# A change to a kernel

A Trainium2 kernel in raw Bass. Each change is traced through the code before it is run; then its result is given, and at the end why.

## The inputs

From the reference program:

~~~python
kernel_name = 'mk_xattn_ffn_d4_seqx_r8_b044a9'
~~~

The reference program's inputs, by name, type and shape:

~~~text
x: float32 [16, 128, 128]
ctx_512: float32 [16, 77, 64]
L0_xattn_Wq: float32 [128, 128]
L0_xattn_bq: float32 [128]
L0_xattn_Wk: float32 [64, 128]
L0_xattn_bk: float32 [128]
L0_xattn_Wv: float32 [64, 128]
L0_xattn_bv: float32 [128]
L0_xattn_Wo: float32 [128, 128]
L0_xattn_bo: float32 [128]
L0_ffn_wr: float32 [128, 8]
L0_ffn_br: float32 [8]
L0_ffn_w1: float32 [8, 128, 512]
L0_ffn_b1: float32 [8, 512]
L0_ffn_w2: float32 [8, 512, 128]
L0_ffn_b2: float32 [8, 128]
L1_xattn_Wq: float32 [128, 1024]
L1_xattn_Wk: float32 [64, 1024]
L1_xattn_Wv: float32 [64, 1024]
L1_xattn_Wo: float32 [1024, 128]
L1_xattn_bo: float32 [128]
L1_ffn_w1: float32 [128, 512]
L1_ffn_b1: float32 [512]
L1_ffn_w2: float32 [512, 128]
L1_ffn_b2: float32 [128]
L2_xattn_ln1_g: float32 [128]
L2_xattn_ln1_b: float32 [128]
L2_xattn_ln2_g: float32 [128]
L2_xattn_ln2_b: float32 [128]
L2_xattn_a1_wq: float32 [16, 128, 32]
L2_xattn_a1_wk: float32 [16, 128, 32]
L2_xattn_a1_wv: float32 [16, 128, 32]
L2_xattn_a1_li1_w: float32 [512, 128]
L2_xattn_a1_li1_b: float32 [128]
L2_xattn_a1_lnx_g: float32 [128]
L2_xattn_a1_lnx_b: float32 [128]
L2_xattn_a1_lny_g: float32 [128]
L2_xattn_a1_lny_b: float32 [128]
L2_xattn_a1_ln3_g: float32 [128]
L2_xattn_a1_ln3_b: float32 [128]
L2_xattn_a1_li2_w: float32 [128, 512]
L2_xattn_a1_li2_b: float32 [512]
L2_xattn_a1_li3_w: float32 [512, 128]
L2_xattn_a1_li3_b: float32 [128]
L2_xattn_a2_wq: float32 [16, 128, 32]
L2_xattn_a2_wk: float32 [16, 64, 32]
L2_xattn_a2_wv: float32 [16, 64, 32]
L2_xattn_a2_li1_w: float32 [512, 128]
L2_xattn_a2_li1_b: float32 [128]
L2_xattn_a2_lnx_g: float32 [128]
L2_xattn_a2_lnx_b: float32 [128]
L2_xattn_a2_lny_g: float32 [64]
L2_xattn_a2_lny_b: float32 [64]
L2_xattn_a2_ln3_g: float32 [128]
L2_xattn_a2_ln3_b: float32 [128]
L2_xattn_a2_li2_w: float32 [128, 512]
L2_xattn_a2_li2_b: float32 [512]
L2_xattn_a2_li3_w: float32 [512, 128]
L2_xattn_a2_li3_b: float32 [128]
L2_ffn_rw1: float32 [128, 128]
L2_ffn_rb1: float32 [128]
L2_ffn_rw2: float32 [128, 8]
L2_ffn_rb2: float32 [8]
L2_ffn_we1: float32 [8, 128, 512]
L2_ffn_be1: float32 [8, 512]
L2_ffn_we2: float32 [8, 512, 128]
L2_ffn_be2: float32 [8, 128]
L3_xattn_Wq: float32 [128, 128]
L3_xattn_Wkv: float32 [256, 64]
L3_xattn_Wo: float32 [128, 128]
L3_ffn_W1: float32 [8, 128, 512]
L3_ffn_W2: float32 [8, 512, 128]
L3_ffn_Wg: float32 [128, 8]
L3_ffn_bg: float32 [8]
~~~

## The kernel

This version passes the check below. Parts that the changes do not touch are left out, as marked.

~~~python
import concourse.bass as bass
import concourse.mybir as mybir
from contextlib import ExitStack
F32 = mybir.dt.float32
BF16 = mybir.dt.bfloat16
U32 = mybir.dt.uint32
ALU = mybir.AluOpType
ACT = mybir.ActivationFunctionType
AX = mybir.AxisListType
B, S, D = 16, 128, 128
CT, CD = 77, 64
CP = 80
H = 16
E, F = 8, 512
FC = F // 128
GB = 4
NG = B // GB
GT = GB * S
BANK = 512
LN_EPS = 1e-5
ROUND8 = 1.5 * 2.0 ** 15
# ... lines 22 to 27 stand in the diff
    at, out = 0, {}
    for name, n in entries:
# ... lines 30 to 56 left out
HALVES = 2
HB = B // HALVES
# ... lines 59 to 66 left out
def group(g):
    return slice(GB * g, GB * g + GB)
# ... lines 69 to 76 left out
    def wait_ge(self, sem, value):
        if self.seen.get(sem.num, 0) < value:
            self.seen[sem.num] = value
            self.engine.wait_ge(sem, value)
# ... lines 81 to 83 left out
    def one(self):
        self.n += 1
        return 1
# ... lines 87 to 91 left out
class Trunk:
    def __init__(self, nc, es, x_in, ctx_in, weights_in, pairs_in, cols_in, wide_in, bias_in, x_out):
# ... lines 94 to 98 left out
        def sem(name):
            return es.enter_context(nc.semaphore(name))
# ... lines 101 to 129 left out
        self.ended = sb("ended", [128, 1], F32)
        self.row_index = sb("row_index", [128, 2, B], U32)
# ... lines 132 to 142 left out
        self.base = self.carve(BASE_AT, 2048).rearrange("p (b d) -> p b d", b=B)
        self.tmp = [self.carve(TMP_AT + 256 * i, 256, BF16) for i in range(2)]
        self.ctx_raw = self.carve(0, B * 2 * CD).rearrange("p (b r c) -> p b r c", b=B, r=2)
        self.pairs_raw = self.carve(PAIRS_AT, N_FIRST_PAIRS)[0:2, :]
# ... lines 147 to 169 stand in the diff
        self.filled, self.scored = sem("filled"), sem("scored")
# ... lines 171 to 181 left out
        self.base_added, self.routed, self.second_loaded = sem("base_added"), sem("routed"), sem("second_loaded")
        self.chosen_set, self.indexed = sem("chosen_set"), sem("indexed")
# ... lines 184 to 193 left out
        self.shift_ready, self.tokens_normed = sem("shift_ready"), sem("tokens_normed")
# ... lines 195 to 197 left out
        self.p_masked, self.w_split, self.shifted = sem("p_masked"), sem("w_split"), sem("shifted")
# ... lines 199 to 205 stand in the diff
            step = STAGE if name in WEIGHTS_IN else MOE_STAGE
            for a in range(0, self.WT[name][1], step):
                self.chunks.append((name, a, min(step, self.WT[name][1] - a)))
            self.w_last[name] = len(self.chunks)
# ... lines 210 to 214 left out
    def carve(self, at, n, dt=F32):
        v = self.area[:, at:at + n]
        return v if dt == F32 else v.bitcast(dt)
# ... lines 218 to 234 left out
        p, c, at = a // (E * F), a // (E * D) % FC, a % (E * D)
# ... lines 236 to 246 left out
    def emptied_at(self, key):
        t = self.turn[key]
        return self.emptied[t % 4], t // 4 + 1
# ... lines 250 to 253 left out
AREA = 24928
# ... lines 255 to 268 left out
OWN_AT = RT_AT + 2 * 512
PW_AT = HL_AT + 2 * 1024
PAIRS_AT = OWN_AT + 2 * HB * D
LATE_ROWS_AT = {1: OWN_AT + 2 * HB * D + 320, 2: OWN_AT + 2 * HB * D}
# ... lines 273 to 275 left out
class Normed:
    def __init__(self, src, dst, gain, shift, number, twice=False, also=None, stored=False):
        self.src, self.dst, self.twice, self.also, self.stored, self.number = src, dst, twice, also, stored, number
        self.gain, self.shift = (v.unsqueeze(1).broadcast_to([128, GB, D]) for v in (gain, shift))
        self.steps = 3
    def group(self, g):
        return self.dst[:, group(g), :]
class Attention:
    def __init__(self, K, name, number, hd, residual, gain=None, bias=None, keys_from_x=False, bo=None, context=None,
                 prepare=None, late=None, affine0=0, splits=None):
        self.affine0 = affine0
        self.name, self.number, self.hd, self.residual, self.gain, self.bias = name, number, hd, residual, gain, bias
        self.keys_from_x, self.bo = keys_from_x, bo
        self.prepare, self.late = prepare, late
# ... lines 290 to 293 left out
        self.rows = 64 if hd == 64 else 32
        self.tiles = tiles = H * self.rows // 128
# ... lines 296 to 385 left out
class Dense:
    KEYS, QUERIES = (128, 96), (0, 64)
    def __init__(self, K, name, number, order, residual, bq=None, bk=None, bv=None, bo=None, late=None, splits=0):
        self.name, self.number, self.order, self.residual, self.late = name, number, order, residual, late
        self.then = None
# ... lines 391 to 395 left out
        at = [0]
# ... lines 397 to 418 left out
    def finished(self, b, slots):
        g, rest = divmod(b - 2 * GB - slots, GB)
        return g if g >= 0 and rest == 0 else None
# ... lines 422 to 428 left out
        at = (2 * (b % GB) + half) * DENSE_HALF + 72 * tile
# ... lines 430 to 433 left out
    def __init__(self, K, name, wname, act_fn, source, accumulate, b1, b2, gain=None, pwl=False, add_source=False,
                 base_loaded=False, split0=0, affine0=0):
        self.split0, self.affine0 = split0, affine0
        self.then = None
        self.name, self.wname, self.act_fn, self.source, self.accumulate = name, wname, act_fn, source, accumulate
# ... lines 439 to 450 left out
class Routed:
    def __init__(self, K, name, number, tile0, act_fn, wr, br, router_hidden, k, home, b1=None, b2=None, add_normed=False,
                 context_too=False):
        self.name, self.number, self.tile0, self.act_fn = name, number, tile0, act_fn
        self.wr, self.br, self.router_hidden, self.k = K.wd(wr), K.wd(br), router_hidden, k
        self.b1, self.b2, self.add_normed, self.context_too = b1, b2, add_normed, context_too
        self.NT = NT = sorted_tiles(k)
        self.chunks, self.where = [], {}
        for half in range(HALVES):
            for a in range(0, NT, GB):
                m = min(GB, NT - a)
# ... lines 462 to 470 stand in the diff
        self.tiles = [K.carve(at, NT * D).rearrange("p (t d) -> p t d", d=D)
                      for at in (AREA - D - NT * D, LATE_ROWS_AT[k])]
        self.then = None
# ... lines 474 to 484 left out
        def small(n, dt=F32):
            at = small_at[0]
            words = n if dt != BF16 else (n + 1) // 2
            small_at[0] = at + -(-words // 4) * 4
            assert small_at[0] <= AREA - D - NT * D
            return K.carve(at, words, dt)[:, 0:n]
# ... lines 491 to 493 left out
        self.rows_f = [small(B) for _ in range(k)]
        self.sums = [[small(4 + E) for _ in range(4)] for _ in range(HALVES)]
        self.first_tile = small(E)
        self.tile_no_u, self.tile_no = small(NT, U32), small(NT)
# ... lines 498 to 503 stand in the diff
            assert ctx_at + B * 2 * CD <= HF_AT and tmp_at + GB * CT <= LATE_ROWS_AT[k]
            self.raw = K.carve(ctx_at, B * 2 * CD).rearrange("p (b r c) -> p b r c", b=B, r=2)
            self.ctx_tmp = [K.carve(tmp_at + GB * CT // 2 * i, GB * CT // 2, BF16) for i in range(2)]
        self.chunk_loads = {}
    def tokens(self, g):
        return self.normed[g // (NG // HALVES)][:, GB * (g % (NG // HALVES)):GB * (g % (NG // HALVES)) + GB, :]
    def rows(self, n):
        half, _, m = self.chunks[n]
        at = self.in_half(n).start
        return self.tiles[half][:, at:at + m, :]
# ... lines 514 to 518 left out
        return sum(m for _, _, m in self.chunks[:n])
    def in_half(self, n):
        half, a, m = self.chunks[n]
        return slice(a - self.NT * half, a - self.NT * half + m)
# ... lines 523 to 527 left out
def tensor_program(K, pe):
    sem = Waiter(pe)
    turns, fills, scored, hidden_n, contracted = Tally(), Tally(), Tally(), Tally(), Tally()
    xn, stages = Tally(), Tally()
# ... lines 532 to 535 left out
    def take(*key):
        t = turns.n
        turns.one()
        K.turn[key] = t
        sem.wait_ge(K.emptied[t % 4], t // 4)
        return K.work[t % 4]
    def filled(ins, *key):
        ins.then_inc(K.filled, fills.one())
        K.fill[key] = fills.n
    def products(out, terms):
        for i, (lhsT, rhs) in enumerate(terms):
            ins = pe.matmul(out, lhsT, rhs, start=i == 0, stop=i == len(terms) - 1)
        return ins
    def turn_group(key, src, ready, normed):
        bank = take(*key)
# ... lines 551 to 558 left out
        bank = take(*key)
# ... lines 560 to 569 left out
    def attention(A):
# ... lines 571 to 582 left out
        def project(g, kind, tile):
# ... lines 584 to 587 left out
            if kind == "q":
# ... lines 589 to 592 left out
                terms = three(high[:, c], low[:, c], K.xT_hi[:, xs], K.xT_lo[:, xs])
# ... lines 594 to 726 left out
            sem.wait_ge(*K.emptied_at((name, "sum", b)))
# ... lines 728 to 763 left out
        before, after = A.first_jobs()
        if (A.begun or A.prepare is not None):
            tokens_turned_for(A, 0)
        for kind, tile in before:
# ... lines 768 to 773 left out
        for kind, tile in after:
# ... lines 775 to 814 left out
    def dense(A):
# ... lines 816 to 885 left out
        def outputs(b):
# ... lines 887 to 891 left out
            for half in range(2):
                n = 2 * b + half
                sem.wait_ge(K.exp_done, A.half0 + n + 1)
                terms = []
# ... lines 896 to 909 left out
        def out_project(b):
            bank = take(name, "out", b)
            sem.wait_ge(*K.emptied_at((name, "t", b)))
            terms = [(A.OT[:, 0], A.ow[0]), (A.OT[:, 1], A.ow[0]), (A.OT[:, 0], A.ow[1])]
# ... lines 914 to 922 left out
        for b in range(B + 4):
# ... lines 924 to 934 left out
            if 0 <= b - 1 < B:
# ... lines 936 to 944 stand in the diff
                if b % GB == 1:
# ... lines 946 to 949 left out
                if b % GB == 3:
                    queries_rows(ahead, (2, 3))
# ... lines 952 to 961 stand in the diff
        begin()
        def hidden(g, columns):
            xs = g % 2
            for c in columns:
# ... lines 966 to 968 left out
                if N.gain is None:
                    sem.wait_ge(*K.emptied_at((name, "x", g)))
                else:
                    sem.wait_ge(K.affine_split, N.affine0 + g + 1)
                terms = three(N.w1[0][:, a:a + 128], N.w1[1][:, a:a + 128], K.xT_hi[:, xs], K.xT_lo[:, xs])
# ... lines 974 to 976 left out
        def contract(g):
# ... lines 978 to 984 left out
            for j in range(GB):
                terms = []
# ... lines 987 to 1005 left out
        for half in range(HALVES if N.then is not None else 0):
            for r in (2 * half, 2 * half + 1):
# ... lines 1008 to 1013 stand in the diff
        end()
    def tokens_turned(R, g):
        turn_group((R.name, "x", g), R.tokens(g), NG * R.number + g + 1, K.tokens_normed)
    def router_hidden(R, g):
        bank = take(R.name, "rh", g)
        sem.wait_ge(*K.emptied_at((R.name, "x", g)))
        filled(products(bank, [(K.wd(R.router_hidden[0]), K.xT[:, g % 2])]), R.name, "rh", g)
    def logits(R, g):
        src, key = K.xT[:, g % 2], (R.name, "x", g)
        if R.router_hidden is not None:
            src, key = R.RT[g % 2], (R.name, "rh", g)
        bank = take(R.name, "logits", g)
        sem.wait_ge(K.load_wide, 16)
        sem.wait_ge(*K.emptied_at(key))
# ... lines 1028 to 1030 left out
    def sort_half(R, half):
        c0 = E * HB * half
        bank = take(R.name, "sort", half)
        sem.wait_ge(K.chosen_set, NG * R.number + NG // HALVES * (half + 1))
        sem.wait_ge(K.sort_ready, R.number + 1)
        pe.matmul(bank[:, 0:HB * E], R.earlier, R.chosen[:, c0:c0 + HB * E], start=True, stop=False,
                  skip_group_check=True)
        for shift in range(1, HB + 1):
# ... lines 1039 to 1051 stand in the diff
        at_w = []
        def load_experts(half):
            sem.wait_ge(K.experts_w, HALVES * R.number + half + 1)
            _, values = K.nc.values_load_multi_w_load_instructions(
# ... lines 1056 to 1058 left out
        def hidden(tile):
# ... lines 1060 to 1062 left out
            sem.wait_ge(*K.emptied_at((name, "tiles", n_chunk)))
# ... lines 1064 to 1071 left out
        bank_of = {}
# ... lines 1073 to 1092 left out
        for tile in range(HALVES * NT + 2):
            if R.k == 1 and tile == 1:
                tokens_turned(R, 3)
            if R.k == 1 and tile == 2:
# ... lines 1097 to 1102 stand in the diff
                hidden(tile)
                n, j = R.where[tile]
                if j == 1 and n + 1 < len(R.chunks):
# ... lines 1106 to 1108 left out
            _, turned = R.context_steps(tile)
# ... lines 1110 to 1125 left out
def scalar_program(K, act):
    sem = Waiter(act)
    hi, w_copies, exps, activated, stages = Tally(), Tally(), Tally(), Tally(), Tally()
# ... lines 1129 to 1143 left out
    def copy_hi(out, bank, key, bias=None):
# ... lines 1145 to 1155 left out
    def bank_of(key):
        return K.work[K.turn[key] % 4]
    def normed(name, src, g, turn="x", behind=None):
# ... lines 1159 to 1175 left out
    def layer_tokens(N, g, A=None):
        xs, key = g % 2, (N.name, "x", g)
        bank = bank_of(key)
        before = K.fill[N.name, "h", g - 2, FC - 1] if g >= 2 else 0
# ... lines 1180 to 1204 left out
    def tokens_turned(R, g):
        key = (R.name, "x", g)
        sem.wait_ge(K.filled, K.fill[key])
        if g >= 2:
            sem.wait_ge(K.filled, K.fill[R.last_logits(g - 2)])
        act.activation(K.xT[:, g % 2], bank_of(key), ACT.Copy).then_inc(K.emptied[K.turn[key] % 4], 1)
# ... lines 1211 to 1216 left out
        key = (R.name, "rh", g)
# ... lines 1218 to 1326 left out
        before, after = A.first_jobs()
        group_turned(0)
        for kind, tile in before:
# ... lines 1330 to 1333 left out
        for kind, tile in after:
# ... lines 1335 to 1376 left out
    def dense(A):
# ... lines 1378 to 1467 left out
        for b in range(B + 4):
# ... lines 1469 to 1476 left out
            if b >= 4:
# ... lines 1478 to 1486 stand in the diff
                    normed(name, A.residual, ahead)
# ... lines 1488 to 1495 left out
                    values(ahead)
# ... lines 1497 to 1502 stand in the diff
    def feed_forward(N):
# ... lines 1504 to 1517 left out
        def interpolands_of(g, c):
            n = FC * g + c
            _, knot, y0, y1 = N.PW[n % 4]
# ... lines 1521 to 1579 left out
    def routed(R):
        name, NT = R.name, R.NT
# ... lines 1582 to 1584 left out
        def load_experts(half):
            sem.wait_ge(K.load_bias, 16 * FC * len(EXPERT_BIAS))
            sem.wait_ge(K.experts_b, HALVES * R.number + half + 1)
            _, values = K.nc.values_load_multi_w_load_instructions(
# ... lines 1589 to 1593 left out
            key = (name, "tiles", n)
# ... lines 1595 to 1655 left out
def vector_program(K, dve):
    sem = Waiter(dve)
    hi, norms, stats, affines, stages = Tally(), Tally(), Tally(), Tally(), Tally()
    recips, chain, scaled = Tally(), Tally(), Tally()
    hidden_split, knots, rounded, base_added = Tally(), Tally(), Tally(), Tally()
    chosen_set, indexed, experts_w, experts_b = Tally(), Tally(), Tally(), Tally()
    tiles, own_added, gate_diffs = Tally(), Tally(), Tally()
# ... lines 1663 to 1667 left out
    def bank_of(key):
        return K.work[K.turn[key] % 4]
    def empty(ins, key):
        ins.then_inc(K.emptied[K.turn[key] % 4], 1)
    def chained(ins):
        ins.then_inc(K.routed, chain.one())
        sem.wait_ge(K.routed, chain.n)
    def norm_stats(src, g, parts=slice(0, 128)):
# ... lines 1676 to 1687 left out
    def split_lo(out, bank, high, key, bias=None):
# ... lines 1689 to 1696 left out
        N = A.prepare
# ... lines 1698 to 1709 left out
        xs, key = g % 2, (N.name, "x", g)
# ... lines 1711 to 1720 left out
        for out, (at, n) in [(K.pairs, (0, N_SHARED_PAIRS))] + [(v, PAIRS[name]) for name, v in K.expert_pairs.items()]:
# ... lines 1722 to 1725 left out
        for at, n in ((64, 64), (160, 32)):
            dve.memset(K.bands[:, :, at:at + n], 0.0)
        for at in (0, 32, 128, 192):
# ... lines 1729 to 1764 left out
        number = {}
# ... lines 1766 to 1768 left out
        N = A.prepare
# ... lines 1770 to 1853 left out
        before, after = A.first_jobs()
# ... lines 1855 to 1859 left out
        for kind, tile in before:
# ... lines 1861 to 1864 left out
        for kind, tile in after:
# ... lines 1866 to 1922 left out
    def dense(A):
        name = A.name
        number = {1: second_norm[name]} if A.begun == 2 else {}
# ... lines 1926 to 2004 left out
        for b in range(B + 4):
# ... lines 2006 to 2033 left out
            if done is not None:
# ... lines 2035 to 2045 stand in the diff
        name = N.name
        number, unfinished = {}, []
        begin()
        def source_added(g):
            if N.add_source:
# ... lines 2051 to 2053 left out
                dve.tensor_tensor(acc, acc, N.source[:, group(g), :], ALU.add).then_inc(K.base_added, base_added.one())
                number["added", g] = base_added.n
        def knots_of(g, c):
            n = FC * g + c
            r1, knot, _, _ = N.PW[n % 4]
            sem.wait_ge(*K.emptied_at((name, "h", g, c)))
            dve.tensor_scalar(knot, r1, ROUND8 + 0.125, ROUND2, ALU.subtract, ALU.add).then_inc(K.knots, knots.one())
            sem.wait_ge(K.knots, knots.n)
            dve.scalar_tensor_tensor(N.above[n % 2], knot, ROUND8 - ROUND2, r1, ALU.add, ALU.subtract).then_inc(K.above_knot, 1)
        def interpolate(g, c):
            n = FC * g + c
            _, _, y0, step = N.PW[n % 4]
# ... lines 2066 to 2153 left out
        if N.then is not None:
            for r in (2, 3):
                tokens_stats(N.then, r)
            route(N.then, 0)
            for r in (2, 3):
# ... lines 2159 to 2164 stand in the diff
            gates()
        end()
    def add_own(R, g):
        bs = group(g)
        sem.wait_ge(K.gathered[g], R.gathered)
        if R.k == 1:
            dve.tensor_tensor(K.x[:, bs, :], K.x[:, bs, :], R.own[g][0], ALU.add).then_inc(K.own_added, own_added.one())
            return
        for c in range(R.k):
            if c:
                sem.wait_ge(K.routed, chain.n)
# ... lines 2176 to 2178 left out
            if c < R.k - 1:
                ins.then_inc(K.routed, chain.one())
# ... lines 2181 to 2185 left out
        bs, key = group(g), (R.name, "logits", g)
# ... lines 2187 to 2210 left out
    def gates():
        for g in range(NG):
            RO, sc = (v[:, group(g), :] for v in (K.routing, K.gate_sc))
            dve.tensor_tensor(sc[:, :, 2:3], RO[:, :, E + 1:E + 2], RO[:, :, E:E + 1],
                              ALU.subtract).then_inc(K.gate_diff, gate_diffs.one())
            sem.wait_ge(K.gate_exp, g + 1)
# ... lines 2217 to 2222 stand in the diff
        sums = R.sums[half]
        totals = bank[:, HB * E:HB * E + E]
        n_tiles = sums[0][:, 4:]
        sem.wait_ge(K.filled, K.fill[key])
        sem.wait_ge(K.sort_ready, R.number + 1)
# ... lines 2228 to 2235 left out
        empty(dve.scalar_tensor_tensor(row_h, R.first_tile.unsqueeze(1).broadcast_to([128, HB, E]), float(S),
                                       by_batch(bank[:, 0:HB * E]), ALU.mult, ALU.add), key)
        sem.wait_ge(*K.emptied_at(key))
        for c in range(R.k):
# ... lines 2240 to 2245 stand in the diff
                                  behind[0:1, :].unsqueeze(1).broadcast_to([1, R.NT, E]), ALU.is_ge))
        chained(dve.tensor_reduce(R.tile_expert[0:1, :], v, AX.X, ALU.add))
        chained(dve.tensor_scalar(R.tile_expert[0:1, :], R.tile_expert[0:1, :], E - 1.0, None, ALU.min))
        ht = R.tile_row(half)
        dve.tensor_scalar(R.expert_w[0:1, ht], R.tile_expert[0:1, :], float(D), None,
                          ALU.mult).then_inc(K.experts_w, experts_w.one())
        dve.tensor_copy(R.expert_b[0:1, ht], R.tile_expert[0:1, :]).then_inc(K.experts_b, experts_b.one())
    def routed(R):
        name, NT = R.name, R.NT
        number = {}
        begin()
        def context_stats():
            sem.wait_ge(K.ctx_again, 32)
# ... lines 2259 to 2269 left out
            m, s, key = R.chunks[n][2], n % 2, (name, "tiles", n)
# ... lines 2271 to 2275 left out
        def contract(tile):
            n, j = R.where[tile]
            _, _, m = R.chunks[n]
            if j % 2 == 1 or j == m - 1:
                key, first, m = (name, "y", n, j // 2), j - j % 2, j % 2 + 1
                sem.wait_ge(K.contracted, R.tile0 + tile + 1)
                sem.wait_ge(K.filled, K.fill[name, "tiles", n])
                parts = bank_of(key)[:, 0:2 * D * m].rearrange("p (t h d) -> p t d h", h=2, d=D)
# ... lines 2284 to 2294 left out
        for tile in range(HALVES * NT + 2):
# ... lines 2296 to 2302 left out
            if R.k == 1 and tile == 2:
# ... lines 2304 to 2309 stand in the diff
                add_tokens(tile)
# ... lines 2311 to 2318 left out
            normed, turned = R.context_steps(tile)
# ... lines 2320 to 2339 left out
def gpsimd_program(K, pool):
    sem = Waiter(pool)
    norms, stages, masks, shifted, steps = Tally(), Tally(), Tally(), Tally(), Tally()
# ... lines 2343 to 2346 left out
    def rstd(parts, bs, twice=False):
# ... lines 2348 to 2357 left out
        pool.tensor_tensor(r, r, K.col("half", 0, n)[parts, :], ALU.pow).then_inc(K.rstd_ready, 1)
# ... lines 2359 to 2363 left out
        N = A.prepare
# ... lines 2365 to 2371 left out
        N = A.prepare
# ... lines 2373 to 2376 left out
    def gather(R, g):
        half = g // (NG // HALVES)
        sem.wait_ge(K.results_saved[half], R.saved)
        for c in range(R.k):
            for b in batches_of(g):
                pool.indirect_dma_start(R.own[g][c][:, b % GB, :], None, R.rows_out[half],
                                        bass.IndirectOffsetOnAxis(ap=K.row_index[:, c, b:b + 1], axis=0),
                                        bounds_check=R.NT * S - 1, oob_is_err=False).then_inc(K.gathered[g], 16)
    def start():
        for v in [K.pairs] + list(K.expert_pairs.values()):
# ... lines 2387 to 2393 stand in the diff
    def attention(A):
        begin()
        N = A.prepare
        def exponentials_lo(b, half):
            n = 2 * b + half
            sem.wait_ge(K.exp_done, A.half0 + n + 1)
            pool.tensor_tensor(A.PL[n % 4][0:A.L], A.PF[n % 4][0:A.L, :].rearrange("p (h q) -> p h q", h=8),
                               A.PH[n % 4][0:A.L], ALU.subtract).then_inc(K.p_split, 1)
        def mask(b, half):
# ... lines 2403 to 2406 left out
            pool.affine_select(out=A.PM[n % 4].rearrange("p (h q) -> p h q", h=8),
                               in_=A.PF[n % 4].rearrange("p (h q) -> p h q", h=8), pattern=[[0, 8], [-1, 128]],
                               compare_op=ALU.is_gt, fill=0.0, base=0, channel_multiplier=1).then_inc(K.p_masked, masks.one())
# ... lines 2410 to 2456 left out
    def dense(A):
# ... lines 2458 to 2466 left out
        def late_values_lo(g):
            sem.wait_ge(K.late_values_hi, NG * A.order + g + 1)
            pool.tensor_tensor(A.last_keys(g % 2, 1)[:, :, :, 0:8], A.VT, A.last_keys(g % 2, 0)[:, :, :, 0:8],
                               ALU.subtract).then_inc(K.late_values_lo, 1)
        def exponentials_lo(b, half):
            n = 2 * b + half
            sem.wait_ge(K.exp_done, A.half0 + n + 1)
            pool.tensor_tensor(A.PL[n % 4], A.PF[n % 4], A.PH[n % 4], ALU.subtract).then_inc(K.p_split, 1)
        for b in range(B + 4):
# ... lines 2476 to 2484 left out
                gather(A.late, 3)
# ... lines 2486 to 2500 stand in the diff
            prepare_sort(N.then)
        for g in range(NG + 1):
            if g < NG:
                if g + 2 < NG:
                    rstd(slice(0, 128), group(g + 2))
                for c in range(FC if N.pwl else 0):
                    n = FC * g + c
                    _, _, y0, step = N.PW[n % 4]
                    sem.wait_ge(K.interpolands, n + 1)
                    pool.tensor_tensor(step, step, y0, ALU.subtract).then_inc(K.steps_ready, steps.one())
# ... lines 2511 to 2517 left out
        if N.next is not None:
            prepare(N.next, 2, 0)
            rstd(slice(0, 128), group(0))
            prepare(N.next, 2, 1)
# ... lines 2522 to 2528 stand in the diff
        sem.wait_ge(K.every_set, R.number + 1)
# ... lines 2530 to 2553 stand in the diff
                    gather(R, g)
            if tile % GB == 2:
# ... lines 2556 to 2575 left out
def sync_program(K, sp):
    sem = Waiter(sp)
    loads = Tally()
    def load_weights(up_to):
        while loads.n < up_to:
            n = loads.n
            name, a, m = K.chunks[n]
            if n >= 2:
# ... lines 2584 to 2593 stand in the diff
            load_weights(min(n + 3, end))
    def start():
        sp.dma_start(K.ctx_raw[0:CT, :, 0, :], K.ctx_in.rearrange("b t c -> t b c")).then_inc(K.load_ctx, 16)
        load_weights(1)
        sp.dma_start(K.x[:, 0:4, :], K.x_in[0:4].rearrange("b t d -> t b d")).then_inc(K.load_first, 16)
        load_weights(2)
        sem.wait_ge(K.load_first, 16)
        sp.dma_start(K.x[:, 4:B, :], K.x_in[4:B].rearrange("b t d -> t b d")).then_inc(K.load_x, 16)
        for i, name in enumerate(EXPERT_BIAS):
            for c in range(FC):
                at = E * (FC * i + c)
                sp.dma_start(K.expert_bias[name][c][:, :], K.bias_in[:, at:at + E]).then_inc(K.load_bias, 16)
        for step in range(2):
            prefetch("start", step)
    def attention(A):
        N = A.prepare
# ... lines 2610 to 2616 left out
        if A.folded:
            sem.wait_ge(K.stage_done, 4 * K.number_of(A.name))
            for half in range(2):
                r, other = slice(64 * half, 64 * half + 64), slice(64 - 64 * half, 128 - 64 * half)
                sp.dma_start(A.swapped[r], A.ctx_t[other, :, 0:CT]).then_inc(K.swapped_loaded, 16)
            sp.dma_start(A.context_raw[0:CT], K.ctx_in.rearrange("b t c -> t b c")).then_inc(K.natural_loaded, 16)
# ... lines 2623 to 2627 left out
    def dense(A):
        sem.wait_ge(K.head_rows_set, 4 * (A.order + 1))
# ... lines 2630 to 2639 stand in the diff
            for g in range(NG):
                sem.wait_ge(K.x1_saved[g], 16)
            sp.dma_start(K.base.rearrange("p b d -> p (b d)"), K.x1_dram).then_inc(K.x1_back, 16)
        if N.pwl:
            sem.wait_ge(K.stage_done, 4 * K.number_of(N.name))
            sp.dma_start(N.w2_f32, K.weights_in[N.wname][:, F:2 * F]).then_inc(K.second_loaded, 16)
# ... lines 2646 to 2662 stand in the diff
            if tile >= 2:
                n, j = R.where[tile - 2]
                half, a, m = R.chunks[n]
                if j == m - 1:
# ... lines 2667 to 2674 stand in the diff
    dense(K.L0x)
    routed(K.L0m)
# ... lines 2677 to 2685 left out
    for g in range(NG):
        sem.wait_ge(K.own_added, K.added_after(K.L3m) - NG + g + 1)
        sp.dma_start(K.x_out[GB * g:GB * g + GB].rearrange("b t d -> t b d"),
                     K.x[:, GB * g:GB * g + GB, :]).then_inc(K.store_x, 16)
    sem.wait_ge(K.store_x, 16 * NG)
def layers(K):
    col, wd = K.col, K.wd
    routed = []
    def attention(*args, **fields):
        return Attention(K, *args, **fields)
    def expert_layer(name, *args, **fields):
# ... lines 2697 to 2707 stand in the diff
    K.L0m = expert_layer("L0m", ACT.Gelu, "L0wr", "L0br", None, 1, "w_b", b1="L0b1", b2="L0b2", context_too=True)
    K.L1x = attention("L1x", 1, 64, K.x, bo="L1bo", late=K.L0m, splits=1)
    K.L1x.late_bias = "L1b1"
    K.L1f = FeedForward(K, "L1f", "L1f", None, K.x, K.x, b1="L1b1", b2="L1b2", pwl=True)
    K.L2a1 = attention("L2a1", 2, 32, K.res2, gain=(col("a1xg"), col("a1xb")), bias=(col("a1yg"), col("a1yb")),
                       keys_from_x=True, bo="a1bo",
                       prepare=Normed(K.x, K.res2, wd("ln1g"), wd("ln1b"), 0, twice=True, stored=True))
    K.L2f1 = FeedForward(K, "L2f1", "L2a1", ACT.Gelu, K.res2, K.base, b1="a1b2", b2="a1b3",
                         gain=(col("a13g"), col("a13b")), add_source=True, base_loaded=True, affine0=8)
    K.L2a2 = attention("L2a2", 3, 32, K.res2, gain=(col("a2xg"), col("a2xb")), context=K.ctx2T, bo="a2bo",
                       prepare=Normed(K.base, K.res2, wd("ln2g"), wd("ln2b"), 1, also=K.x), affine0=12)
    K.L2f2 = FeedForward(K, "L2f2", "L2a2", ACT.Gelu, K.res2, K.x, b1="a2b2", b2="a2b3",
                         gain=(col("a23g"), col("a23b")), add_source=True, split0=FC * NG, affine0=16)
    K.L2m = expert_layer("L2m", ACT.Silu, "L2rw2", "L2rb2", ("L2rw1", "L2rb1"), 2, "w_a", b1="L2be1",
                         b2="L2be2", add_normed=True)
# ... lines 2723 to 2731 left out
def trunk_program(nc, x_in, ctx_in, weights_in, pairs_in, cols_in, wide_in, bias_in, x_out):
    es = ExitStack()
    with es:
        K = Trunk(nc, es, x_in, ctx_in, weights_in, pairs_in, cols_in, wide_in, bias_in, x_out)
        layers(K)
        with nc.Block() as block:
            @block.tensor
            def _(e):
                tensor_program(K, e)
            @block.scalar
            def _(e):
                scalar_program(K, e)
            @block.vector
            def _(e):
                vector_program(K, e)
            @block.gpsimd
            def _(e):
                gpsimd_program(K, e)
            @block.sync
            def _(e):
                sync_program(K, e)
def pack(inp):
# ... lines 2754 to 2766 left out
    def chunks(m):
# ... lines 2768 to 2869 left out
~~~

## The check

Each version is built for the chip and then run in the instruction-level simulator with its race detector on. The run must end, and the outputs must be finite and agree with the reference within bounds. A version can fail by a data race, a semaphore race, a deadlock, NaN or inf, wrong values, a read of memory that it has not written, or a refusal by the build. The simulator fills memory that was never written with NaN and refuses most reads of bytes that still belong to an earlier tile.

## Change 1, to the kernel above

~~~diff
--- before.py
+++ after.py
@@ -22,6 +22,7 @@
 ROUND2 = 1.5 * 2.0 ** 21
 LENT_FROM = E * F
 ROUND0 = 2.0 ** 23
+ROUND1 = 1.5 * 2.0 ** 23
 STAGE = 640
 MOE_STAGE = 512
 def table(entries):
@@ -147,23 +148,24 @@
         self.pair_hi = self.carve(AREA - D - (N_FIRST_PAIRS + 1) // 2, (N_FIRST_PAIRS + 1) // 2, BF16)[0:2, 0:N_FIRST_PAIRS]
         self.late_raw, self.late_pairs = self.expert_pairs["L0b2"][0:2, :].bitcast(F32), self.expert_pairs["L0b2"][:, 0:F]
         self.late_hi = self.routing.rearrange("p b n -> p (b n)")[0:2, 128:128 + F // 2].bitcast(BF16)
-        self.zero_row = self.carve(AREA - D, D)
         self.ident = self.wd("ident")
         n_sorted = sorted_tiles(2)
-        self.sorted_in, self.sorted_out = (
-            [nc.dram_tensor(f"sorted_{way}{half}", [n_sorted * S, D], F32, kind="Internal").ap()
-             for half in range(HALVES)] for way in ("in", "out"))
+        self.sorted_out = [nc.dram_tensor(f"sorted_out{half}", [n_sorted * S, D], F32, kind="Internal").ap()
+                           for half in range(HALVES)]
+        self.token_rows = [nc.dram_tensor(f"token_rows{half}", [HB * S, D], F32, kind="Internal").ap()
+                           for half in range(HALVES)]
         self.x1_dram = nc.dram_tensor("x1_dram", [128, B * D], F32, kind="Internal").ap()
         self.load_first, self.load_ident = sem("load_first"), sem("load_ident")
         self.load_pairs = sem("load_pairs")
         self.load_wide = sem("load_wide")
         self.load_x, self.load_small, self.load_ctx = sem("load_x"), sem("load_small"), sem("load_ctx")
         self.load_bias = sem("load_bias")
-        self.ctx_again, self.rows_zeroed, self.store_x = sem("ctx_again"), sem("rows_zeroed"), sem("store_x")
+        self.ctx_again, self.store_x = sem("ctx_again"), sem("store_x")
         self.stage_loaded = [sem(f"stage{i}_loaded") for i in range(2)]
         self.x1_saved, self.x1_back = [sem(f"x1_saved{g}") for g in range(NG)], sem("x1_back")
-        self.scattered = [sem(f"scattered{half}") for half in range(HALVES)]
-        self.tiles_loaded = [sem(f"tiles_loaded{n}") for n in range(HALVES * -(-n_sorted // GB))]
+        self.tokens_stored = [sem(f"tokens_stored{half}") for half in range(HALVES)]
+        self.inverted, self.sources = sem("inverted"), sem("sources")
+        self.tiles_gathered = [sem(f"tiles_gathered{n}") for n in range(HALVES * -(-n_sorted // GB))]
         self.results_saved = [sem(f"results_saved{half}") for half in range(HALVES)]
         self.gathered = [sem(f"gathered{g}") for g in range(NG)]
         self.stage_done = sem("stage_done")
@@ -199,7 +201,7 @@
         self.fourths_set, self.outputs_split = sem("fourths_set"), sem("outputs_split")
         self.steps_ready = sem("steps_ready")
         self.pairs_zeroed = sem("pairs_zeroed")
-        self.zero_set, self.sort_ready, self.every_set = sem("zero_set"), sem("sort_ready"), sem("every_set")
+        self.sort_ready, self.every_set = sem("sort_ready"), sem("every_set")
         self.turn, self.fill = {}, {}
         at, self.chunks, self.w_last = 0, [], {}
         for name in LOADS:
@@ -462,9 +464,7 @@
                 self.where.update({half * NT + a + j: (len(self.chunks), j) for j in range(m)})
                 self.chunks.append((half, half * NT + a, m))
         self.half_chunks = len(self.chunks) // HALVES
-        self.rows_in = [v[0:NT * S, :] for v in K.sorted_in]
         self.rows_out = [v[0:NT * S, :] for v in K.sorted_out]
-        self.in_tiles = [v.rearrange("(t p) d -> p t d", p=S) for v in self.rows_in]
         self.out_tiles = [v.rearrange("(t p) d -> p t d", p=S) for v in self.rows_out]
         self.normed = [K.dest[home][:, half, 512:512 + 2 * HB * D].bitcast(F32).rearrange("p (b d) -> p b d", b=HB)
                        for half in range(HALVES)]
@@ -498,6 +498,21 @@
         self.passed, self.tile_expert = small(NT * E), small(NT)
         self.NT_ROW = -(-NT // 4) * 4
         self.expert_w, self.expert_b = small(HALVES * self.NT_ROW, U32), small(HALVES * self.NT_ROW, U32)
+        self.token_rows = K.token_rows
+        self.counts_u, self.counts = small(S + HB + 1, U32), small(S + HB + 1, BF16)
+        self.at_tile, self.tile_of, self.place_of = small(HB), small(HB, BF16), small(HB, BF16)
+        self.source_f, self.source = small(NT), small(HALVES * NT, U32)
+        n_place, n_ids = HB * S // 2, HB * NT
+        self.at_place, self.ids, self.in_tile = [], [], []
+        for at in (AREA - D - NT * D, LATE_ROWS_AT[k]):
+            self.at_place.append([K.carve(at + n_place * c, n_place, BF16).rearrange("p (b s) -> p b s", b=HB)
+                                  for c in range(k)])
+            at += k * n_place
+            self.ids.append([K.carve(at + n_ids * c, n_ids, BF16).rearrange("p (b n) -> p b n", b=HB) for c in range(k)])
+            at += k * n_ids
+            self.in_tile.append([K.carve(at + n_ids // 2 * c, n_ids // 2, BF16).rearrange("p (b t) -> p b t", b=HB)
+                                 for c in range(k)])
+        assert k * (n_place + n_ids + n_ids // 2) <= NT * D
         self.w1, self.w2 = K.moe_w1, K.moe_w2
         if context_too:
             ctx_at, tmp_at = NT * D, OWN_AT + 2 * HB * D
@@ -936,9 +951,6 @@
                 turn_maxima(b - 1)
             if b < B:
                 row_maxima(b, (2, 3))
-            g = A.finished(b, 1)
-            if g is not None:
-                tokens_turned(A.then, g)
             if ahead < NG:
                 if b % GB == 0:
                     project_keys(ahead)
@@ -952,10 +964,16 @@
                     values(ahead)
             if b >= 4:
                 out_project(b - 4)
+            g = A.finished(b, 1)
+            if g is not None:
+                tokens_turned(A.then, g)
+            g = A.finished(b, 2)
             if g is not None:
                 logits(A.then, g)
-            if b == 14:
+            if b == 15:
                 sort_half(A.then, 0)
+            if b == 16:
+                invert(A.then, 0)
         end()
     def feed_forward(N):
         name = N.name
@@ -1008,6 +1026,8 @@
                 tokens_turned(N.then, r)
             for r in (2 * half, 2 * half + 1):
                 router_hidden(N.then, r)
+            if half == 1:
+                invert(N.then, 0)
             for r in (2 * half, 2 * half + 1):
                 logits(N.then, r)
             sort_half(N.then, half)
@@ -1039,13 +1059,18 @@
             ins = pe.matmul(bank[:, E * shift:E * (HB + 1)], R.every, R.chosen[:, c0:c0 + E * (HB + 1 - shift)],
                             start=False, stop=shift == HB, skip_group_check=True)
         filled(ins, R.name, "sort", half)
+    def invert(R, half):
+        bank = take(R.name, "source", half)
+        sem.wait_ge(K.inverted, R.indexed0 + R.k * half + R.k)
+        terms = [(R.at_place[half][c][:, b, :], R.ids[half][c][:, b, :]) for c in range(R.k) for b in range(HB)]
+        filled(products(bank[:, 0:2 * R.NT], terms), R.name, "source", half)
     def routed(R):
         name, NT = R.name, R.NT
         begin()
         def turn_chunk(n):
             _, _, m = R.chunks[n]
             bank = take(name, "tiles", n)
-            sem.wait_ge(K.tiles_loaded[n], R.chunk_loads[n])
+            sem.wait_ge(K.tiles_gathered[n], R.chunk_loads[n])
             for j in range(m):
                 ins = pe.transpose(bank[:, S * j:S * j + S], R.rows(n)[:, j, :], K.ident)
             filled(ins, name, "tiles", n)
@@ -1097,6 +1122,8 @@
                 logits(R, 3)
             if R.k == 1 and tile == 4:
                 sort_half(R, 1)
+            if tile == 6:
+                invert(R, 1)
             if tile == NT:
                 load_experts(1)
             if tile < HALVES * NT:
@@ -1478,9 +1505,6 @@
                 turn_outputs(b - 4)
             if 0 <= b - 1 < B:
                 turn_maxima(b - 1)
-            g = A.finished(b, 1)
-            if g is not None:
-                tokens_turned(A.then, g)
             if ahead < NG:
                 if b % GB == 0:
                     keys_hi(ahead)
@@ -1497,6 +1521,9 @@
             g = A.finished(b, 0)
             if g is not None:
                 tokens_normed(A.then, g)
+            g = A.finished(b, 1)
+            if g is not None:
+                tokens_turned(A.then, g)
             for n in K.loads_of(name, b):
                 split_weights(n, lent)
         end()
@@ -2035,11 +2062,13 @@
                 shift_of(done, routed_norm[A.then.name, done])
             if b >= 4:
                 out_project(b - 4)
-            g = A.finished(b, 1)
+            g = A.finished(b, 2)
             if g is not None:
                 route(A.then, g)
-            if b == 14:
+            if b == 15:
                 sort_half(A.then, 0)
+            if b == 16:
+                sources(A.then, 0)
         end()
         tokens_stats(A.then, 3)
     def feed_forward(N):
@@ -2159,6 +2188,7 @@
                 shift_of(r, routed_norm[N.then.name, r])
             route(N.then, 1)
             sort_half(N.then, 0)
+            sources(N.then, 0)
             for r in (2, 3):
                 route(N.then, r)
             sort_half(N.then, 1)
@@ -2217,6 +2247,29 @@
             chained(dve.tensor_scalar(sc[:, :, 3:4], sc[:, :, 2:3], 1.0, None, ALU.add))
             chained(dve.reciprocal(sc[:, :, 3:4], sc[:, :, 3:4]))
             chained(dve.tensor_tensor(sc[:, :, 2:3], sc[:, :, 2:3], sc[:, :, 3:4], ALU.mult))
+    def one_hots(R, half, c):
+        rows = R.rows_f[c][:, HB * half:HB * half + HB]
+        in_tile, ids, at_place = R.in_tile[half][c], R.ids[half][c], R.at_place[half][c]
+        if c == half == 0:
+            dve.tensor_copy(R.counts, R.counts_u)
+        chained(dve.tensor_scalar(R.at_tile, rows, 1.0 / S, 0.5 - 0.5 / S, ALU.mult, ALU.subtract))
+        chained(dve.tensor_scalar(R.tile_of, R.at_tile, ROUND1, ROUND1, ALU.add, ALU.subtract))
+        dve.tensor_tensor(in_tile, R.counts[:, 0:R.NT].unsqueeze(1).broadcast_to([128, HB, R.NT]),
+                          R.tile_of.unsqueeze(2).broadcast_to([128, HB, R.NT]), ALU.is_equal)
+        chained(dve.scalar_tensor_tensor(R.place_of, R.tile_of, -float(S), rows, ALU.mult, ALU.add))
+        dve.tensor_tensor(ids[:, :, 0:R.NT], in_tile,
+                          R.counts[:, S:S + HB].unsqueeze(2).broadcast_to([128, HB, R.NT]), ALU.mult)
+        dve.tensor_tensor(ids[:, :, R.NT:2 * R.NT], in_tile,
+                          R.counts[:, S + HB:S + HB + 1].unsqueeze(2).broadcast_to([128, HB, R.NT]), ALU.mult)
+        dve.tensor_tensor(at_place, R.counts[:, 0:S].unsqueeze(1).broadcast_to([128, HB, S]),
+                          R.place_of.unsqueeze(2).broadcast_to([128, HB, S]), ALU.is_equal).then_inc(K.inverted, 1)
+    def sources(R, half):
+        key = (R.name, "source", half)
+        parts = bank_of(key)[:, 0:2 * R.NT].rearrange("p (h t) -> p t h", h=2)
+        sem.wait_ge(K.filled, K.fill[key])
+        empty(dve.tensor_reduce(R.source_f, parts, AX.X, ALU.add), key)
+        sem.wait_ge(*K.emptied_at(key))
+        dve.tensor_copy(R.source[:, R.NT * half:R.NT * half + R.NT], R.source_f).then_inc(K.sources, 1)
     def sort_half(R, half):
         hb, key = slice(HB * half, HB * half + HB), (R.name, "sort", half)
         bank = bank_of(key)
@@ -2240,6 +2293,8 @@
             chained(dve.tensor_tensor(picked_h, row_h, K.routing[:, hb, (2 + c) * E:(3 + c) * E], ALU.mult))
             chained(dve.tensor_reduce(R.rows_f[c][:, hb], picked_h, AX.X, ALU.add))
             dve.tensor_copy(K.row_index[:, c, hb], R.rows_f[c][:, hb]).then_inc(K.indexed, indexed.one())
+        for c in range(R.k):
+            one_hots(R, half, c)
         v = R.passed[0:1, :].rearrange("p (t e) -> p t e", e=E)
         chained(dve.tensor_copy(R.tile_no[0:1, :], R.tile_no_u[0:1, :]))
         chained(dve.tensor_tensor(v, R.tile_no[0:1, :].unsqueeze(2).broadcast_to([1, R.NT, E]),
@@ -2304,6 +2359,8 @@
                 route(R, 3)
             if R.k == 1 and tile == 3:
                 sort_half(R, 1)
+            if tile == 5:
+                sources(R, 1)
             if R.context_too and tile == 10:
                 context_stats()
             if R.add_normed and tile < NG:
@@ -2387,7 +2444,6 @@
             ins = pool.memset(v[:, :].bitcast(F32), 0.0)
         ins.then_inc(K.pairs_zeroed, 1)
         pool.memset(K.ones[:, :], 1.0)
-        pool.memset(K.zero_row, 0.0).then_inc(K.zero_set, 1)
         sem.wait_ge(K.load_small, 16)
         rstd(slice(0, 128), group(0))
         end()
@@ -2486,15 +2542,15 @@
             if 0 <= b - 2 < B:
                 exponentials_lo(b - 2, 0)
                 exponentials_lo(b - 2, 1)
-            if b == 15:
-                scatter(A.then, 0, range(0, 5))
             if b == 16:
-                scatter(A.then, 0, range(5, HB))
+                sorted_tokens(A.then, 0, range(2))
             for n in K.loads_of(A.name, b):
                 split_weights(n)
         sem.wait_ge(K.p_split, A.split0 + 2 * B)
         pool.memset(K.ended[:, :], 0.0).then_inc(K.stage_done, stages.one())
+        sorted_tokens(A.then, 0, range(2, 2 * GB))
         rstd(slice(0, 128), group(3))
+        sorted_tokens(A.then, 0, range(2 * GB, A.then.NT))
     def feed_forward(N):
         begin()
         if N.then is not None:
@@ -2522,7 +2578,9 @@
         if N.then is not None:
             for r in (2, 3):
                 rstd(slice(0, 128), group(r))
-            scatter(N.then, 0, range(HB))
+            pool.memset(K.ended[:, :], 0.0).then_inc(K.stage_done, stages.one())
+            sorted_tokens(N.then, 0, range(N.then.NT))
+            return
         end()
     def prepare_sort(R):
         pool.memset(R.every, 1.0).then_inc(K.every_set, 1)
@@ -2530,24 +2588,27 @@
         pool.affine_select(out=R.earlier, in_=R.every, pattern=[[1, S]], compare_op=ALU.is_gt, fill=0.0, base=0,
                            channel_multiplier=-1)
         pool.iota(R.tile_no_u[0:1, :], pattern=[[1, R.NT]], base=0, channel_multiplier=0)
+        pool.iota(R.counts_u[:, 0:S], pattern=[[1, S]], base=0, channel_multiplier=0)
+        pool.iota(R.counts_u[:, S:S + HB], pattern=[[S, HB]], base=0, channel_multiplier=0)
+        pool.iota(R.counts_u[:, S + HB:S + HB + 1], pattern=[[1, 1]], base=0, channel_multiplier=1)
         for v in R.sums[0] + R.sums[1]:
             ins = pool.memset(v[:, 0:4], 0.0)
         ins.then_inc(K.sort_ready, 1)
-    def scatter(R, half, batches):
-        sem.wait_ge(K.rows_zeroed, 16 * HALVES)
-        sem.wait_ge(K.tokens_normed, NG * R.number + NG // HALVES * (half + 1))
-        for c in range(R.k):
-            sem.wait_ge(K.indexed, R.indexed0 + R.k * half + c + 1)
-            for b in batches:
-                pool.indirect_dma_start(R.rows_in[half], bass.IndirectOffsetOnAxis(
-                    ap=K.row_index[:, c, HB * half + b:HB * half + b + 1], axis=0), R.normed[half][:, b, :], None,
-                    bounds_check=R.NT * S - 1, oob_is_err=False).then_inc(K.scattered[half], 16)
+    def sorted_tokens(R, half, tiles):
+        sem.wait_ge(K.tokens_stored[half], 16 * (NG // HALVES) * (R.number + 1))
+        sem.wait_ge(K.sources, HALVES * R.number + half + 1)
+        for tile in range(R.NT * half + tiles.start, R.NT * half + tiles.stop):
+            n, j = R.where[tile]
+            pool.indirect_dma_start(R.rows(n)[:, j, :], None, R.token_rows[half],
+                                    bass.IndirectOffsetOnAxis(ap=R.source[:, tile:tile + 1], axis=0),
+                                    bounds_check=HB * S - 1, oob_is_err=False).then_inc(K.tiles_gathered[n], 16)
     def routed(R):
         NT = R.NT
         begin()
-        scatter(R, 1, range(HB))
+        sorted_tokens(R, 1, range(2 * GB))
         if R.context_too:
             rstd(slice(0, CT), slice(0, B))
+        sorted_tokens(R, 1, range(2 * GB, NT))
         for tile in range(HALVES * NT + 2):
             if tile == NT + 1:
                 for g in range(NG // HALVES):
@@ -2584,10 +2645,6 @@
                 sem.wait_ge(K.w_split, n - 1)
             sp.dma_start(K.stage[:, n % 2, 0:m], K.weights_in[name][:, a:a + m]).then_inc(K.stage_loaded[n % 2], 16)
             loads.one()
-    def zero_rows(rows):
-        sem.wait_ge(K.zero_set, 1)
-        sp.dma_start(rows.rearrange("(t p) d -> p t d", p=S),
-                     K.zero_row.unsqueeze(1).broadcast_to([128, rows.shape[0] // S, D])).then_inc(K.rows_zeroed, 16)
     def prefetch(stage, step):
         end = K.after_load["L0x"] if stage in ("start", "L0x") else K.after_load[stage]
         for n in K.loads_of(stage, step):
@@ -2630,10 +2687,9 @@
         sp.dma_start(A.KX[1][96:128].rearrange("p t b n -> p (t b n)"),
                      A.KX[0][96:128].rearrange("p t b n -> p (t b n)")).then_inc(K.head_rows_copied, 16)
         for b in range(B + 4):
-            if A.late is None and b in (3, 7):
-                zero_rows(K.sorted_in[b // GB])
             prefetch(A.name, b)
-        load_tiles(A.then, 0)
+            if b == 13:
+                store_tokens(A.then, 0)
     def feed_forward(N):
         if N.base_loaded:
             sem.wait_ge(K.stage_done, 4 * K.number_of(N.name))
@@ -2646,17 +2702,16 @@
         for g in range(NG + 1):
             prefetch(N.name, g)
         if N.then is not None:
-            load_tiles(N.then, 0)
-    def load_tiles(R, half):
-        for n, (h, _, _) in enumerate(R.chunks):
-            if h == half:
-                sem.wait_ge(K.scattered[half], R.scattered)
-                sp.dma_start(R.rows(n), R.in_tiles[half][:, R.in_half(n), :]).then_inc(K.tiles_loaded[n], 16)
+            store_tokens(N.then, 0)
+    def store_tokens(R, half):
+        for g in range(NG // HALVES):
+            sem.wait_ge(K.tokens_normed, NG * R.number + NG // HALVES * half + g + 1)
+            sp.dma_start(R.token_rows[half].rearrange("(b p) d -> p b d", p=S)[:, group(g), :],
+                         R.tokens(NG // HALVES * half + g)).then_inc(K.tokens_stored[half], 16)
     def routed(R):
         NT = R.NT
         if R.context_too:
             sem.wait_ge(K.stage_done, 4 * K.number_of(R.name))
-            sem.wait_ge(K.rows_zeroed, 16 * HALVES)
             for r in range(2):
                 sp.dma_start(R.raw[0:CT, :, r, :], K.ctx_in.rearrange("b t c -> t b c")).then_inc(K.ctx_again, 16)
         for tile in range(HALVES * NT + 2):
@@ -2667,8 +2722,8 @@
                     for pair in range((m + 1) // 2):
                         sem.wait_ge(*K.emptied_at((R.name, "y", n, pair)))
                     sp.dma_start(R.out_tiles[half][:, R.in_half(n), :], R.rows(n)).then_inc(K.results_saved[half], 16)
-            if tile == 10:
-                load_tiles(R, 1)
+            if tile == 0:
+                store_tokens(R, 1)
             if tile % GB == 2:
                 prefetch(R.name, tile // GB)
     start()
@@ -2697,11 +2752,10 @@
         tile0 = sum(HALVES * r.NT for r in routed)
         R = Routed(K, name, len(routed), tile0, *args, **fields)
         R.saved = 16 * sum(r.half_chunks for r in routed + [R])
-        R.scattered = 16 * HB * sum(r.k for r in routed + [R])
         R.gathered = 16 * GB * sum(r.k for r in routed + [R])
         R.indexed0 = HALVES * sum(r.k for r in routed)
         for n in range(len(R.chunks)):
-            R.chunk_loads[n] = 16 * sum(n < len(r.chunks) for r in routed + [R])
+            R.chunk_loads[n] = 16 * sum(r.chunks[n][2] for r in routed + [R] if n < len(r.chunks))
         routed.append(R)
         return R
     K.L0x = Dense(K, "L0x", 0, 0, K.x, bq=col("L0bq"), bk=col("L0bk"), bv=col("L0bv"), bo="L0bo")
~~~

### Trace

1. The hunks in order.
   - `ROUND1` is added.
   - `zero_row`, `sorted_in`, `rows_zeroed`, `scattered`, `tiles_loaded` and `zero_set` go. `token_rows`, `tokens_stored`, `inverted`, `sources` and `tiles_gathered` come.
   - `Routed` gains the small tables `counts_u`, `counts`, `at_tile`, `tile_of`, `place_of`, `source_f`, `source`. It also gains `at_place`, `ids`, `in_tile`, carved over the two tile regions.
   - Dense on TensorE: `tokens_turned` moves later in its trip, `logits` goes one trip later, `sort_half` to b = 15, `invert` to b = 16. The feed-forward gets `invert`.
   - Routed on TensorE: the wait becomes `tiles_gathered`, and `invert(R, 1)` enters at tile 6.
   - ScalarE moves `tokens_turned`. VectorE gets `one_hots` and `sources`.
   - GpSimd replaces `scatter` by `sorted_tokens`, adds three `iota`, and moves its stage increment earlier.
   - Sync replaces `zero_rows` and `load_tiles` by `store_tokens`. `chunk_loads` is recounted.

2. Arithmetic of the inversion. A row r = 128q + j gives `at_tile` = q + j/128 - 0.5 + 1/256, between q - 0.496 and q + 0.496. Adding and subtracting 1.5·2^23, where fp32 spacing is 1, gives q. `place_of` is then j.
   - `counts` holds 0..127, then 0, 128, ..., 896, then the partition number. All of these are exact in bf16.
   - The product sums `at_place * ids` into 128b in one half of the columns and p in the other, and `sources` adds the halves. The result is at most 1023, which is `HB * S - 1`.
   - A place without a token gets 0, so it gathers row 0: finite, and no token's `row_index` points there.
   - The target `(b p) d` row is 128b + p, the same number.

3. Shapes and sizes. `n_place` = 512 words hold 8·128 bf16; `n_ids` = 8·NT words hold 8·2·NT bf16; half of that holds `in_tile`. If `sorted_tiles(2)` is 23, the assert compares 2·(512 + 184 + 92) = 1576 with 2944. The Trainium skill's PSUM page limits one output to 512 fp32 columns, and 2·NT is far below. Both matmul operands are bf16 in SBUF. `tensor_reduce` has a PSUM input and an fp32 SBUF output, legal for VectorE.
   - Growth in `small` is near 300 words. Its start lies in left-out lines, so no total can be formed.

4. Does a gather overwrite one-hots that TensorE still reads? `at_place[half]` begins where `tiles[half]` begins.
   - VectorE writes them and increments `K.inverted`; TensorE waits for `R.indexed0 + R.k * half + R.k`.
   - `one_hots` increments k times per half and `indexed0` is 2 × the earlier k's, so all needed increments are covered.
   - TensorE's last product increments `filled`, `sources` waits for it and increments `K.sources`, and `sorted_tokens` waits for `HALVES * R.number + half + 1` before any DMA. That chain orders the overwrite.

5. VectorE dependencies inside `one_hots`. `counts` is copied before the chained `at_tile`. `in_tile` is issued before the chained `place_of`, and `ids` comes after that wait. The VectorE queue is strict FIFO, so the wait on a later instruction covers the earlier one. `at_place` reads `place_of` after its wait. `counts_u` comes from GpSimd before the memset that increments `sort_ready`, and `sort_half` waits for that before `one_hots`. `source_f` is read after `emptied_at(key)`. Closed.

6. Dense timing by hand. `finished(b, 1)` is at b = 9, 13, 17 for groups 0, 1, 2; `finished(b, 2)` at 10, 14, 18. Group 3 would be 21 and 22, outside `range(20)`, and stays in `routed`.
   - `sort_half` at 15 needs groups 0 and 1 routed: VectorE does that at 10 and 14.
   - `invert` at 16 needs VectorE's trip 15, and `sources` at 16 needs that fill. TensorE's trip 16 work precedes `invert`, so no cycle shows.
   - GpSimd waits for `sources` at b = 16 after `exponentials_lo(14)`. Consumers of batch 14 can proceed, and batch 15 belongs to trip 17.
   - Sync's `store_tokens` at 13 needs `tokens_normed` of group 1, issued by ScalarE at 12.

7. Could `logits` one trip later let another writer replace `K.xT[:, g % 2]`? ScalarE waits `filled` of `last_logits(g - 2)` for g = 2 at b = 17, and logits of group 0 are issued at b = 10. Whether other Dense buffers share `xT` is in left-out lines.

8. Feed-forward bank order from TensorE is x0, x1, rh0, rh1, l0, l1, sort0, x2, x3, rh2, rh3, source0, l2, l3, sort1. source0 reuses the bank of x2, emptied by ScalarE. sort1 reuses that of rh3. VectorE drains l0, l1, sort0, source0, l2, l3, sort1 in that same order. No inversion appears.

9. Routed: VectorE waits in `sources(R, 1)` at its tile 5 for TensorE's tile 6. `sort_half` for k = 1 stands with the same offset, 3 against 4. `invert` precedes `hidden(6)`, so VectorE's trip 5 need only follow TensorE's trip 5. Bank reuse: the latest takes before it are chunk 2's turn, a y pair, perhaps the sort, and an older y pair or chunk 1. The bank four turns back is an early one, not chunk 2's. The contract placement is left out, so this is likely rather than certain.

10. Does GpSimd block something else? It waits in `sorted_tokens(R, 1, range(8))` for `sources` and for `tokens_stored[1]`. Sync stores group 3 at tile 0, needing its norm. `rstd(group(3))` stands in Dense before the last gathers, with nothing pending on half 1. The context `rstd` keeps its place before the loop, and first-half chunks were gathered before `routed`. The second half's first chunk is within the first 8 tiles, ahead of that wait. Closed.

11. Counts. `sorted_tokens` makes m DMAs of 16 per chunk, and `chunk_loads` is 16 × the sum of m over the layers. `tokens_stored` gets 32 per layer and half, waited in full. Full counts matter because the skill's DMA page says only the full increment means that all data landed. Both waits reach the full total, so no partial count is accepted.

12. Removed waits. `gather` waits only for `results_saved`, while `row_index` was formerly ordered on GpSimd by `K.indexed`. VectorE issues that copy before `one_hots`, and GpSimd waits for `K.sources`, later in the same queue, so the order stays. `normed` is read by the store, whose `tokens_stored` GpSimd waits for before the gathers TensorE needs. The `rows_zeroed` waits go with the zeroing, since every row of each tile is now gathered.

13. Early use of the regions. Half 1 of `L2m` has one-hots written at the end of `L2f2`, before that stage ends. By then VectorE has waited for the contractions that feed the final norms. `ctx_tmp` needs 308 words below an offset of 320, so it stays clear of half 1 of `L0m`. The rest of the map is left out.

14. GpSimd's stage increment now precedes the remaining gathers. Other engines may begin `routed`, but TensorE waits for `tiles_gathered[n]` before reading a tile, so nothing is read early.

15. Weighed: no fault was found in the printed lines. The riskiest access is the gather over the one-hot tables, closed by `sem.wait_ge(K.sources, HALVES * R.number + half + 1)`. Residual risk is the unseen area map and the tile 5 against tile 6 placement. The forecast is a pass.

Verdict before the run: it passes the check (chance of passing: 77 in 100).

### Result

The version passed the check. It also gave the right result on a Trainium2 chip.

## Why change 1 passed

A near version failed with a semaphore race:

~~~text
SemaphoreRace: SP (I-27778) increments semaphore 118:tokens_stored from 96 to 112 and is not ordered after Pool (I-27055)'s wait for it >= 96, which can be met by SP (I-27774) (incremented it to 80), SP (I-27776) (incremented it to 96) and also by SP (I-27776) (incremented it to 96) and this update: on hardware the wait may pass after either.
~~~

From that version to this one (the hunks that bear on the fault; 3 others are left out):

~~~diff
--- before.py
+++ after.py
@@ -162,8 +161,8 @@
         self.load_x, self.load_small, self.load_ctx = sem("load_x"), sem("load_small"), sem("load_ctx")
         self.load_bias = sem("load_bias")
-        self.ctx_again, self.rows_zeroed, self.store_x = sem("ctx_again"), sem("rows_zeroed"), sem("store_x")
+        self.ctx_again, self.store_x = sem("ctx_again"), sem("store_x")
         self.stage_loaded = [sem(f"stage{i}_loaded") for i in range(2)]
         self.x1_saved, self.x1_back = [sem(f"x1_saved{g}") for g in range(NG)], sem("x1_back")
-        self.tokens_stored = sem("tokens_stored")
+        self.tokens_stored = [sem(f"tokens_stored{half}") for half in range(HALVES)]
         self.inverted, self.sources = sem("inverted"), sem("sources")
         self.tiles_gathered = [sem(f"tiles_gathered{n}") for n in range(HALVES * -(-n_sorted // GB))]
@@ -2598,5 +2596,5 @@
         ins.then_inc(K.sort_ready, 1)
     def sorted_tokens(R, half, tiles):
-        sem.wait_ge(K.tokens_stored, 32 * (HALVES * R.number + half + 1))
+        sem.wait_ge(K.tokens_stored[half], 16 * (NG // HALVES) * (R.number + 1))
         sem.wait_ge(K.sources, HALVES * R.number + half + 1)
         for tile in range(R.NT * half + tiles.start, R.NT * half + tiles.stop):
@@ -2710,5 +2708,5 @@
             sem.wait_ge(K.tokens_normed, NG * R.number + NG // HALVES * half + g + 1)
             sp.dma_start(R.token_rows[half].rearrange("(b p) d -> p b d", p=S)[:, group(g), :],
-                         R.tokens(NG // HALVES * half + g)).then_inc(K.tokens_stored, 16)
+                         R.tokens(NG // HALVES * half + g)).then_inc(K.tokens_stored[half], 16)
     def routed(R):
         NT = R.NT
~~~

The easiest place to break is the count on the DRAM store of the tokens. A DMA's increments may land in any order against a later DMA's, so a wait on a shared counter is sound only if each increment beyond the awaited total is ordered after the wait or after the increments that the wait counts.

The near version used one `K.tokens_stored` for both halves and waited for `32 * (HALVES * R.number + half + 1)`. The value 96 is layer number 1, half 0. The message shows SP raising the counter from 96 to 112, which is half 1's first store, not ordered after Pool's wait for 96. Sync issues `store_tokens(R, 1)` waiting only for `tokens_normed`, so Pool may still be waiting on half 0, and half 0's own stores need not have completed.

Here each half has its own semaphore, `.then_inc(K.tokens_stored[half], 16)`, and the wait is `16 * (NG // HALVES) * (R.number + 1)`: 32 for layer number 0, 64 for number 1, and 32 more with each further routed layer. Two stores per half and layer make exactly that total. The next increment on the same semaphore belongs to the next routed layer, whose tokens are normed only after this layer's gathers have been consumed. The Trainium skill's DMA page states the hazard: with two DMAs in flight on one semaphore, a later one's early engine completions can fill the count. The race rule is the message's.

The trace in hindsight. The forecast was right. Step 11 decided it: `tokens_stored` "gets 32 per layer and half, waited in full". It recounts correctly, but its reason covers only completeness; it does not say that the separate semaphore per half keeps half 1's stores out of half 0's wait, the fault the near version had.

Step 12 holds: in each half, NT gathers of 128 rows fill all NT tiles, so no row needs zeroing.

Steps 7, 9 and 13 rested on left-out lines; step 3 took 23 for `sorted_tiles(2)` as a supposition. The simulator pass settles the doubts over bank order and region overlap for the simulator, and the chip run gave the right result.

To carry over. When DMA stores for two halves signal completion, check that each increment past a wait's total is ordered after that wait or after the increments it counts; if one is ordered after neither, a semaphore for each half removes the race.
